# A change to a kernel

A Trainium2 kernel in raw Bass. Each change is traced through the code before it is run; then its result is given, and at the end why.

## The inputs

The reference program's inputs, by name, type and shape:

~~~text
x: float32 [8, 512, 512]
ctx_1024: float32 [8, 120, 512]
L0_xattn_Wk: float32 [512, 512]
L0_xattn_Wv: float32 [512, 512]
L0_xattn_bv: float32 [512]
L0_xattn_Wq: float32 [512, 512]
L0_xattn_bq: float32 [512]
L0_xattn_Wo: float32 [512, 512]
L0_xattn_bo: float32 [512]
L0_ffn_Wg: float32 [512, 8]
L0_ffn_bg: float32 [8]
L0_ffn_W1: float32 [8, 512, 512]
L0_ffn_b1: float32 [8, 512]
L0_ffn_W2: float32 [8, 512, 512]
L0_ffn_b2: float32 [8, 512]
~~~

## The kernel

This version passes the check below. Parts that the changes do not touch are left out, as marked.

~~~python
import concourse.bass as bass
from concourse import mybir
from contextlib import ExitStack
F32 = mybir.dt.float32
F16 = mybir.dt.float16
I32 = mybir.dt.int32
ALU = mybir.AluOpType
ACT = mybir.ActivationFunctionType
AX = mybir.AxisListType
P = 128
D = 512
C = D // P
B = 8
S = 512
K = 120
E = 8
T = B * S
EM = E + 1
EPS = 1e-5
SCALE = float(D) ** -0.5
NT = T // P
U = 8
G = 4
NTURN = NT // U
ROW = D + 4
SPAN = P + T
DUMMY = E * SPAN
NJ = (T + E * (P - 1)) // P
R = 8
LAG = 3
NE = 8
NEARLY_GROUPS = 4
NJL = NJ - NE
FIRST = NE + 3
NJTURN = (NJ - FIRST) // R
HI_ROW, LO_ROW = 64, 96
BIAS_ROWS = LO_ROW + E
BIAS_LO = 32
UP_BANK = (0, 2)
DOWN_BANK = (3, 6)
SPREAD_BANK = (4, 5, 7)
SPREADS = {5: (2, 1), 6: (2, 1), 7: (1, 1)}
POOL_UNITS = tuple(range(0, 8))
HIGH_AT = {8: (48,), 9: (49,), 12: (50,), 13: (51,), 16: (52,), 17: (53,), 18: (54,), 20: (55,), 21: (56,), 23: (57,),
           24: (58,), 25: (59,), 27: (60,), 28: (61,), 29: (62,), 30: (63,)}
LOW_AT = {10: (48, 49), 14: (50, 51), 18: (52, 53), 19: (54,), 22: (55, 56), 24: (57,), 25: (58,), 26: (59,), 28: (60,),
          29: (61,), 30: (62,), 31: (63,)}
OOB = T + 1
NW = 2 * C
WSCALE = 64.0
NEARLY = E - 2
GAP = 2
M = 2
NM = 4
def need(eng, sem, value):
    if not (isinstance(value, int) and value <= 0):
        eng.wait_ge(sem, value)
def wait_apart(eng, sem, value, waits):
    if isinstance(value, int):
        return need(eng, sem, value)
    eng.wait_ge(sem, value)
    eng.sem_inc(waits, 1)
class Count:
    def __init__(self, sem, base=0):
        self.sem, self.base, self.n = sem, base, 0
    def inc(self, ins):
        self.n += 1
        return ins.then_inc(self.sem, 1)
    @property
    def value(self):
        return self.base + self.n
class Slot:
    def __init__(self, base, turn=0):
        self.base, self.i = base, turn
    def __add__(self, n):
        return Slot(self.base + n, self.i)
    def __sub__(self, n):
        return Slot(self.base - n, self.i)
    @property
    def j(self):
        return self.i * R + self.base
    @property
    def buf(self):
        return self.base % R
    @property
    def turn(self):
        return self.i + self.base // R
    @property
    def half(self):
        return self.base % 2
    @property
    def pair(self):
        return self.i * (R // 2) + self.base // 2
    @property
    def real(self):
        return not isinstance(self.j, int) or 0 <= self.j < NJ
def early(t):
    return isinstance(t.j, int) and t.j < NE
def is_tile(t):
    return not isinstance(t, int) or 0 <= t < NT
def build(nc, x, ctx_in, Wk, Wv, bv, Wq, bq, Wo, bo, Wg, bg, W1, b1, W2, b2, out):
    x_rows = x.rearrange("b s d -> (b s) d")
    out_rows = out.rearrange("b s d -> (b s) d")
    routed = nc.dram_tensor("routed_rows", (E * SPAN + P, ROW), F32, kind="Internal").ap()
    hidden = nc.dram_tensor("hidden_blocks", (2 * C * P, P), F32, kind="Internal").ap()
    ctx = ExitStack()
    with ctx:
        def sb(name, shape, dt=F32):
            return ctx.enter_context(nc.sbuf_tensor(name, shape, dt))
        def sem(name):
            return ctx.enter_context(nc.semaphore(name))
# ... lines 112 to 129 left out
        before = sb("strictly_before", [P, P], F16)
# ... lines 131 to 135 left out
        first_pick = sb("first_pick_rank", [P, E])
        half = sb("minus_half", [P, NT])
        brow12 = sb("bias_rows", [3 * C, P])
        bcol = sb("bias_columns", [P, 3 * C])
# ... lines 140 to 218 left out
        def xn2_in_of(t):
            return xn2_early[t.half] if isinstance(t.j, int) and t.j < C else xn2_in[t.half]
        def hid_of(t):
            return hid_early if t.half and isinstance(t.j, int) and t.j < NE - 3 else hid[t.half]
        def hid_in_of(t):
            return hid_in_early if t.half and isinstance(t.j, int) and t.j < NE - 3 else hid_in[t.half]
        bank = [ctx.enter_context(nc.psum_tensor(f"bank{n}", [P, D], F32)) for n in range(8)]
        ranks = bank[1][:, 0:G * E]
# ... lines 227 to 247 left out
        pool_waits = sem("pool_waits_passed")
        sp_waits = sem("sync_waits_passed")
        pre_mm = sem("preparation_products")
        pre_act = sem("preparation_copies_act")
# ... lines 252 to 288 left out
        h_done = sem("hidden_done")
        hc_done = sem("hidden_copied")
        hw_in = [sem(f"hidden_written_{n}") for n in range(2)]
        hl_in = [sem(f"hidden_by_column_blocks_loaded_{n}") for n in range(2)]
        ht_done = sem("hidden_turned")
        g_done = sem("gelu_done")
# ... lines 295 to 299 left out
        NCONST = 17
        def shared(n):
            return n - sum(1 for m in POOL_UNITS if m < n)
        def split_by(eng, n):
            if n in POOL_UNITS:
                eng.wait_ge(pool_split, POOL_UNITS.index(n) + 1)
            else:
                eng.wait_ge(low_done, shared(n) + 1)
        jobs = []
        def job(eng, count=1):
            jobs.extend([eng] * count)
            return len(jobs) - count
        J_KQ = job("both", C)
        J_BIAS = job("dve")
        J_GSUM = job("dve")
        J_WOT = job("act", C)
        J_CTX = job("both", B)
        J_OV = job("both", C)
        J_U = job("act")
        J_WOG = job("act")
        J_KEYS = [job("act") for _ in range(C)]
        J_WVG = job("act")
        J_KEYS += [job("act") for _ in range(C)]
        J_VB = job("dve")
        J_VGB = job("dve")
        J_KB = job("act", 2)
        J_VG = job("dve")
        J_VAL = job("dve", B)
        NJOBS = len(jobs)
        def copies(who, n=NJOBS - 1):
            return sum(1 for w in jobs[:n + 1] if w in (who, "both"))
        def copied(eng, n):
            if jobs[n] != "both":
                eng.wait_ge(pre_act if jobs[n] == "act" else pre_dve, copies(jobs[n], n))
            else:
                eng.wait_ge(pre_dve, copies("dve", n))
        def each_step(eng, step, first, end, head=None):
            for n in range(first, FIRST):
                step(Slot(n))
            with eng.Fori(0, NJTURN) as i:
                if head is not None:
                    head(i)
                for q in range(R):
                    step(Slot(FIRST + q, i))
            for n in range(FIRST + R * NJTURN, end):
                step(Slot(n))
        block = ctx.enter_context(nc.Block())
        @block.sync
        def _(sp):
            def chunked(w):
                return w.rearrange("(c p) n -> p c n", p=P)
            def load_expert(e, loaded):
                for m, w in enumerate((W1, W2)):
                    sp.dma_start(wall[:, bass.ds((e * NW + m * C + GAP) * D, C * D)].rearrange("p (c n) -> p c n", c=C),
                                 w[bass.ds(e, 1)].rearrange("e (p c) n -> p (e c) n", c=C)).then_inc(loaded, 16)
            for c in range(C):
                sp.dma_start(wk_sb[:, c, :], chunked(Wk)[:, c, :]).then_inc(wkq_in[c], 16)
                sp.dma_start(wq_sb[:, c, :], chunked(Wq)[:, c, :]).then_inc(wkq_in[c], 16)
            def load_group(n):
                g = n % NM
                need(sp, stats1, M * (n - NM + 1))
                sp.dma_start(xm[:, M * g:M * (g + 1), :],
                             x_rows[P * M * n:P * M * (n + 1), :].rearrange("(t p) d -> p t d", p=P)).then_inc(xg_in[g], 16)
            sp.dma_start(wo_sb, chunked(Wo)).then_inc(ld["wo"], 16)
            for h in range(2):
                sp.dma_start(ctx_nat[0:K, 4 * h:4 * h + 4, :],
                             ctx_in[4 * h:4 * h + 4].rearrange("b k d -> k b d")).then_inc(ctx_half[h], 16)
            sp.dma_start(wv_sb, chunked(Wv)).then_inc(ld["wv"], 16)
            for n in range(NM):
                load_group(n)
            for n in range(NM, NT // M):
                if n % NM == 0 and n // NM <= NEARLY - 2:
                    load_expert(n // NM - 1, w_early[n // NM - 1])
                load_group(n)
            load_expert(3, w_early[3])
            sp.wait_ge(stats1, NT)
            load_expert(NEARLY - 2, w_early[NEARLY - 2])
            sp.wait_ge(pre_mm, J_WVG + 1)
            def load_x(t, u):
                need(sp, x1_done, 2 * t - 2 * U + 2)
                sp.dma_start(xs[:, u, :], x_rows[bass.ds(t * P, P), :]).then_inc(x_in[u], 16)
            for u in range(U):
                if u == C:
                    load_expert(NEARLY - 1, w_early[NEARLY - 1])
                    sp.wait_ge(pre_mm, NJOBS)
                    sp.wait_ge(pre_dve, copies("dve"))
                    sp.wait_ge(bias_parts, 2)
                    for row in (HI_ROW, LO_ROW):
                        sp.dma_start(b_stage[row:row + E, :], b2).then_inc(b_in, 16)
                load_x(u, u)
            load_expert(E - 2, w_late)
            with sp.Fori(1, NTURN - 1) as i:
                for u in range(U):
                    load_x(i * U + u, u)
            def load_last_x(u):
                sp.wait_ge(pv_done, G * xs2_batches[u])
                sp.dma_start(xs2[u], x_rows[(NT - U + u) * P:(NT - U + u + 1) * P, :]).then_inc(x_last_in[u], 16)
            def load_last_expert(u):
                sp.wait_ge(x1_done, 2 * (NT - 2 * U + u) + 2)
                w = (W1, W2)[u // C][E - 1].rearrange("(p c) n -> p c n", c=C)
                sp.dma_start(xs[:, u, :], w[:, u % C, :]).then_inc(w_last[u], 16)
            for u in range(U - 1):
                load_last_x(u)
            for u in range(C):
                load_last_expert(u)
            load_last_x(U - 1)
            for u in range(C, U):
                load_last_expert(u)
            sp.wait_ge(early_tabled, 4)
            def first_rows(j, n):
                return nc.values_load_multi_w_load_instructions(
                    table[0:1, 0, bass.ds(j, n)], engines=[mybir.EngineType.SP], min_val=0, max_val=DUMMY,
                    skip_runtime_bounds_check_because="the table holds rows of the spans or the dummy rows")[1]
            def load_rows(t, start):
                if early(t):
                    sp.wait_ge(x1_done, 2 * (NT - U + t.j) + 2)
                wait_apart(sp, out_sent[t.buf], 16 * t.turn, sp_waits)
                sp.dma_start(rrow[t.buf], routed[bass.ds(start, P), :]).then_inc(row_in[t.buf], 16)
            starts = dict(enumerate(first_rows(0, NE)))
            for u in range(U):
                sp.wait_ge(sent[u], 16 * ((NEARLY_GROUPS + 1 - u // G) // 2))
            sp.wait_ge(pad_out, 16 * (E + 1))
            def load_blocks(t, start):
                if isinstance(t.j, int) and t.j < 2:
                    sp.wait_ge(pv_done, G * ((b2_at + 2 * D - 1) // (2 * D) + 1))
                if isinstance(t.j, int) and t.j == C:
                    sp.wait_ge(tx_done, NT)
                wait_apart(sp, x2t_done, t.j - 1, sp_waits)
                for q in range(C):
                    sp.dma_start(xn2_in_of(t)[32 * q:32 * (q + 1), :].rearrange("j (a w) -> j a w", a=C),
                                 routed[bass.ds(start, P), P * q:P * (q + 1)].rearrange("(a j) w -> j a w", a=C))\
                        .then_inc(xn2_at[t.half], 16)
            for n in range(2):
                load_blocks(Slot(n), starts[n])
                load_rows(Slot(n), starts[n])
            def write_hidden(t):
                wait_apart(sp, hc_done, t.j + 1, sp_waits)
                sp.dma_start(hidden[P * C * t.half:P * C * (t.half + 1), :].rearrange("(q p) w -> p q w", q=C),
                             hid_of(t).rearrange("p (q w) -> p q w", q=C)).then_inc(hw_in[t.half], 16)
            def load_hidden(t):
                if isinstance(t.j, int) and t.j == 1:
                    sp.wait_ge(pv_done, G * ((b2_at + 4 * D - 1) // (2 * D) + 1))
                wait_apart(sp, hw_in[t.half], 16 * t.pair + 16, sp_waits)
                wait_apart(sp, ht_done, t.j - 1, sp_waits)
                sp.dma_start(hid_in_of(t), hidden[P * C * t.half:P * C * (t.half + 1), :]
                             .rearrange("(r a) w -> r (a w)", a=C)).then_inc(hl_in[t.half], 16)
            def late_ready():
                sp.wait_ge(tabled, 4)
                for u in range(U):
                    sp.wait_ge(sent[u], 16 * NTURN)
            def step(t):
                if t.real:
                    write_hidden(t)
                if isinstance(t.j, int) and t.j == NE - 4:
                    load_hidden(t)
                    late_ready()
                    starts.update(enumerate(first_rows(NE, FIRST + 4 - NE), NE))
                if isinstance(t.j, int) and t.j == FIRST + R * NJTURN:
                    starts.update(enumerate(first_rows(t.j + 3, NJ - t.j - 3), t.j + 3))
                if (t + 4).real:
                    load_blocks(t + 4, starts[(t + 4).base])
                if (t + 3).real and not (isinstance(t.j, int) and t.j < -1):
                    load_rows(t + 3, starts[(t + 3).base])
                if t.real and not (isinstance(t.j, int) and t.j == NE - 4):
                    load_hidden(t)
            def turn_rows(i):
                starts.update(enumerate(first_rows((Slot(FIRST + 3, i)).j, R + 1), FIRST + 3))
            each_step(sp, step, -2, NJ, turn_rows)
        @block.gpsimd
        def _(pool):
            seq = Count(pool_seq)
            def link(ins):
                seq.inc(ins)
                pool.wait_ge(pool_seq, seq.value)
            nc.gpsimd.memset(ones_f[:, :], 1.0).then_inc(consts, 1)
            nc.gpsimd.memset(ones_h[:, :], 1.0).then_inc(consts, 1)
            nc.gpsimd.memset(half[:, :], -0.5).then_inc(consts, 1)
            nc.gpsimd.memset(key_bias, 0.0).then_inc(consts, 1)
            nc.gpsimd.memset(bias_rows, 0.0).then_inc(consts, 1)
            nc.gpsimd.iota(seen[:, 0, :], pattern=[[SPAN // P, E]], base=1, channel_multiplier=0,
                           allow_small_or_imprecise_dtypes=True).then_inc(consts, 1)
            link(nc.gpsimd.memset(ident[:, :], 0.0))
            nc.gpsimd.affine_select(out=ident[:, :], in_=ident[:, :], compare_op=ALU.not_equal, fill=1.0, base=0,
                                    pattern=[[-1, P]], channel_multiplier=1).then_inc(consts, 1)
            link(nc.gpsimd.memset(before[:, :], 1.0))
            nc.gpsimd.affine_select(out=before[:, :], in_=before[:, :], compare_op=ALU.is_gt, fill=0.0, base=0,
                                    pattern=[[1, P]], channel_multiplier=-1).then_inc(consts, 1)
            nc.gpsimd.memset(b_split[:, :], 0.0).then_inc(consts, 1)
            link(nc.gpsimd.memset(expert_hot[:, :], 0.0))
            link(nc.gpsimd.affine_select(out=expert_hot[:, :], in_=expert_hot[:, :], compare_op=ALU.not_equal, fill=1.0,
                                         base=-HI_ROW, pattern=[[-1, E]], channel_multiplier=1))
            nc.gpsimd.affine_select(out=expert_hot[:, :], in_=expert_hot[:, :], compare_op=ALU.not_equal, fill=1.0,
                                    base=-LO_ROW, pattern=[[-1, E]], channel_multiplier=1).then_inc(consts, 1)
            nc.gpsimd.iota(base_row[:, :], pattern=[[SPAN, E]], base=P, channel_multiplier=0,
                           allow_small_or_imprecise_dtypes=True).then_inc(consts, 1)
            nc.gpsimd.iota(first_pick[:, :], pattern=[[-1, E]], base=E, channel_multiplier=0,
                           allow_small_or_imprecise_dtypes=True).then_inc(consts, 1)
            nc.gpsimd.iota(jota[:, :], pattern=[[1, NJ]], base=0, channel_multiplier=0,
                           allow_small_or_imprecise_dtypes=True).then_inc(consts, 1)
            nc.gpsimd.iota(negj[:, :], pattern=[[-P, NJ]], base=-P - DUMMY, channel_multiplier=0,
                           allow_small_or_imprecise_dtypes=True).then_inc(consts, 1)
            nc.gpsimd.memset(cum[:, :, :], 0.0).then_inc(consts, 1)
            nc.gpsimd.memset(wg_mid[:, :, E], -1.0 / D).then_inc(consts, 1)
            nc.gpsimd.iota(eota[:, :], pattern=[[1, E]], base=0, channel_multiplier=0,
                           allow_small_or_imprecise_dtypes=True).then_inc(consts, 1)
            link(nc.gpsimd.memset(pad_row, 0.0))
            link(nc.gpsimd.memset(pad_row[:, D + 2:D + 3].bitcast(I32), OOB))
            ids = rows[:, :, D + 2].bitcast(I32)
            def split(n):
                pool.wait_ge(w_early[n // NW], 32)
                if n >= GAP:
                    split_by(pool, n - GAP)
                src = wall[:, (n + GAP) * D:(n + GAP + 1) * D]
                hi, lo = (w_split[:, n * 2 * D + D * h:n * 2 * D + D * (h + 1)] for h in range(2))
                link(nc.gpsimd.tensor_scalar(src, src, WSCALE, 1.0, ALU.mult, ALU.mult))
                link(nc.gpsimd.tensor_scalar(hi, src, 1.0, 0.0, ALU.mult, ALU.add))
                nc.gpsimd.tensor_tensor(lo, src, hi, ALU.subtract).then_inc(pool_split, 1)
            for n in POOL_UNITS:
                split(n)
            pool.wait_ge(stats1, NT)
            link(nc.gpsimd.tensor_scalar(ve1[:, :], mv1[:, :, 1], EPS, 1.0, ALU.add, ALU.mult))
            link(nc.gpsimd.tensor_tensor(rstd1[:, :], ve1[:, :], half[:, :], ALU.pow))
            link(nc.gpsimd.tensor_scalar(negm1[:, :], mv1[:, :, 0], -1.0, 0.0, ALU.mult, ALU.add))
            nc.gpsimd.tensor_scalar(za[:, :].rearrange("p (t e) -> p t e", t=NT)[:, :, E], negm1[:, :], 1.0, 0.0, ALU.mult,
                                    ALU.add).then_inc(scal1, 1)
            nc.gpsimd.tensor_tensor(nmr1[:, :], negm1[:, :], rstd1[:, :], ALU.mult).then_inc(scal1, 1)
            nc.gpsimd.tensor_tensor(std1[:, :], ve1[:, :], rstd1[:, :], ALU.mult).then_inc(scal1, 1)
            for e in range(E + 1):
                pool.dma_start(routed[SPAN * e:SPAN * e + P, :], pad_row).then_inc(pad_out, 16)
            pool.wait_ge(pre_mm, NJOBS)
            pool.wait_ge(pre_dve, copies("dve"))
            link(nc.gpsimd.iota(ids, pattern=[[P, U]], base=0, channel_multiplier=1))
            def scale(c, n, g):
                gs = slice(G * g, G * (g + 1))
                wait_apart(pool, stats2, G * n + G, pool_waits)
                c.inc(nc.gpsimd.tensor_scalar(ve2[:, gs], sum_sq[:, gs], 1.0 / D, EPS, ALU.mult, ALU.add))
                wait_apart(pool, pool_seq, c.value, pool_waits)
                c.inc(nc.gpsimd.tensor_tensor(rows[:, gs, D + 1], ve2[:, gs], half[:, 0:G], ALU.pow))
                wait_apart(pool, pool_seq, c.value, pool_waits)
                c.inc(nc.gpsimd.tensor_scalar(rows[:, gs, D], z[:, gs, E], -1.0, 0.0, ALU.mult, ALU.add))
                c.inc(nc.gpsimd.tensor_scalar(negm2[:, gs], z[:, gs, E], 1.0, 0.0, ALU.mult, ALU.add))
                c.inc(nc.gpsimd.tensor_tensor(zs[:, :, :], z[:, gs, 0:E],
                                              rows[:, gs, D + 1].unsqueeze(2).to_broadcast([P, G, E]), ALU.mult))
                wait_apart(pool, pool_seq, c.value, pool_waits)
                nc.gpsimd.tensor_tensor(zl[:, :, :], zs[:, :, :], bg_bc[:, :].unsqueeze(1).to_broadcast([P, G, E]),
                                        ALU.add).then_inc(scal2, 1)
                c.inc(nc.gpsimd.tensor_tensor(rows[:, gs, D + 3], ve2[:, gs], rows[:, gs, D + 1], ALU.mult))
                for j in range(G * g, G * (g + 1)):
                    c.inc(nc.gpsimd.tensor_scalar(rows[:, j, 0:D], rows[:, j, 0:D], negm2[:, j:j + 1],
                                                  rows[:, j, D + 1:D + 2], ALU.add, ALU.mult))
                wait_apart(pool, pool_seq, c.value, pool_waits)
            def route(n, g):
                wait_apart(pool, slotted, n + 1, pool_waits)
                for j in range(G * g, G * (g + 1)):
                    pool.indirect_dma_start(routed, bass.IndirectOffsetOnAxis(ap=slot_i[:, j:j + 1], axis=0),
                                            rows[:, j, :], None).then_inc(sent[j], 16)
            def renumber(c, i, g):
                gs = slice(G * g, G * (g + 1))
                for j in range(G * g, G * (g + 1)):
                    wait_apart(pool, sent[j], i * 16 + 16, pool_waits)
                c.inc(nc.gpsimd.tensor_scalar(ids[:, gs], ids[:, gs], float(P * U), 1.0, ALU.add, ALU.mult))
                wait_apart(pool, pool_seq, c.value, pool_waits)
            pool.wait_ge(ld["bg"], 16)
            pool.wait_ge(consts, NCONST)
            pool.wait_ge(b_in, 32)
            for row in (HI_ROW, LO_ROW):
                nc.gpsimd.tensor_scalar(b_split[row:row + E, :], b_stage[row:row + E, :], WSCALE, 1.0, ALU.mult, ALU.mult)\
                    .then_inc(b_high, 1)
# ... lines 568 to 581 left out
            def send(t):
                wait_apart(pool, out_done, t.j + 1, pool_waits)
                ids_of = bass.IndirectOffsetOnAxis(ap=rrow[t.buf][:, D + 2:D + 3].bitcast(I32), axis=0)
                pool.indirect_dma_start(out_rows, ids_of, rrow[t.buf][:, 0:D], None, bounds_check=T - 1,
                                        oob_is_err=False).then_inc(out_sent[t.buf], 16)
            def step(t):
                if t.real:
                    if isinstance(t.j, int) and t.j == NE:
                        pool.wait_ge(bc_done, E)
                    residual(t)
                if (t - 4).real:
                    if t.base == FIRST + 1:
                        for r in range(R):
                            pool.wait_ge(out_sent[r], 16)
                    send(t - 4)
# ... lines 597 to 607 left out
        def _(act):
# ... lines 609 to 614 left out
            def copy(n, dst, src, scale=1.0):
                assert jobs[n] in ("act", "both")
                act.wait_ge(pre_mm, n + 1)
                nc.scalar.activation(dst, src, ACT.Copy, scale=scale).then_inc(pre_act, 1)
            def high(n):
                if n >= GAP:
                    split_by(act, n - GAP)
                nc.scalar.activation(w_split[:, bass.ds(n * 2 * D, D)], wall[:, bass.ds((n + GAP) * D, D)],
                                     ACT.Copy, scale=WSCALE).then_inc(high_done, 1)
            for k in range(C):
                n = J_KQ + k
                copy(n, kq[:, 0, k, :], bank[n % 8][:, :], WSCALE)
            for k in range(C):
                n = J_WOT + k
                copy(n, woT[:, k, :], bank[n % 8][:, :])
            for b in range(B):
                n = J_CTX + b
                copy(n, ctxT[:, 0, :, K * b:K * (b + 1)], bank[n % 8][:, 0:C * K].rearrange("p (c s) -> p c s", c=C))
            act.dma_start(bo_bc, bo.partition_broadcast(P)).then_inc(ld["bo"], 16)
            act.dma_start(bg_bc[:, :], bg.partition_broadcast(P)).then_inc(ld["bg"], 16)
            for k in range(C):
                n = J_OV + k
                copy(n, ov[:, 0, k, :], bank[n % 8][:, :], WSCALE)
                if k == C - 1:
                    n = J_U
                    copy(n, row_weights[:, :, 0], bank[n % 8][:, 0:C], SCALE)
                    n = J_WOG
                    copy(n, wo_gate[:, :, :], bank[n % 8][:, 0:C * EM].rearrange("p (c e) -> p c e", c=C))
            for m in range(2 * C):
                if m == C:
                    n = J_WVG
                    copy(n, row_weights[:, :, 1:1 + EM], bank[n % 8][:, 0:C * EM].rearrange("p (c e) -> p c e", c=C))
                    act.wait_ge(pre_act, copies("act", J_WVG))
                    nc.scalar.activation(row_split[:, 0, :, :], row_weights[:, :, :], ACT.Copy, scale=WSCALE)\
                        .then_inc(rows_split, 1)
                n = J_KEYS[m]
                c, h = m // 2, m % 2
                dst = kvb[:, 4 * h:4 * h + 4, 0, P * c:P * c + K]
                copy(n, dst, bank[n % 8][:, 0:4 * K].rearrange("p (b k) -> p b k", b=4), SCALE / WSCALE)
                if m % C == 0:
                    act.wait_ge(w_early[1 + m // C], 32)
                for q in range(2):
                    high(NW + 2 * m + q)
            act.wait_ge(consts, NCONST)
            for h in range(2):
                n = J_KB + h
                copy(n, key_bias.rearrange("o (b k) -> o b k", b=B)[:, 4 * h:4 * h + 4, 0:K],
                     bank[n % 8][0:1 + EM, 0:4 * K].rearrange("p (b k) -> p b k", b=4), 1.0 / WSCALE)
            act.wait_ge(pre_act, copies("act", J_KB + 1))
            nc.scalar.activation(bias_rows[0:1, :], key_bias[0:1, :], ACT.Copy).then_inc(bias_parts, 1)
            def high_of(e):
                act.wait_ge(w_early[e], 32)
                for n in range(e * NW, (e + 1) * NW):
                    high(n)
            high_of(NEARLY - 3)
            high_of(NEARLY - 2)
            def normalise(t, j, turn):
                last = isinstance(t, int) and t >= NT - U
                act.wait_ge(x_last_in[j] if last else x_in[j], 16 if last else turn * 16 + 16)
                need(act, tx_done, t - 1)
                src = xs2[j] if last else xs[:, j, :]
                nc.scalar.activation(xn_of[t % 2], src, ACT.Identity, bias=nmr1[:, bass.ds(t, 1)],
                                     scale=rstd1[:, bass.ds(t, 1)]).then_inc(xn_ready, 1)
            def xT(t, j):
                act.wait_ge(tx_done, t + 1)
                need(act, s_done, t - 1)
                nc.scalar.activation(xnT[j % 2], bank[0][:, :].rearrange("p (c t) -> p c t", c=C),
                                     ACT.Copy).then_inc(xT_done, 1)
            def exp(t, j):
                act.wait_ge(s_read, 2 * t + 2)
                need(act, pt_done, t - 1)
                nc.scalar.activation(prob[j % 2], bank[2 + j % 2][:, 0:K], ACT.Exp, bias=negmax[:, j:j + 1],
                                     accum_out=rowsum[:, j:j + 1]).then_inc(exp_done, 1)
            def spread(t, j):
                act.wait_ge(x1_done, 2 * t + 2)
                need(act, stats2, t)
                nc.scalar.activation(squares[:, :], rows[:, j, 0:D], ACT.Square, bias=z[:, j, E:EM],
                                     accum_out=sum_sq[:, j:j + 1]).then_inc(stats2, 1)
            def step(k, j, turn):
                if is_tile(k):
                    xT(k, j)
                if is_tile(k - 4) and (j - 4) % G == G - 1:
                    spread(k - 4, (j - 4) % U)
                if is_tile(k + 2):
                    normalise(k + 2, (j + 2) % U, turn + (j + 2) // U)
                if is_tile(k - 1):
                    exp(k - 1, (j - 1) % U)
                if is_tile(k - 4) and (j - 4) % G < G - 1:
                    spread(k - 4, (j - 4) % U)
            act.wait_ge(scal1, 3)
            step(-2, U - 2, -1)
            act.wait_ge(pre_mm, J_VG + 1)
            act.wait_ge(bias_parts, 2)
            step(-1, U - 1, -1)
            high_of(NEARLY - 1)
            act.wait_ge(pre_mm, NJOBS)
            for k in range(0, NT):
                step(k, k % U, k // U)
                for n in HIGH_AT.get(k, ()):
                    if n == NEARLY * NW:
                        act.wait_ge(w_late, 32)
                    if n >= (E - 1) * NW:
                        act.wait_ge(w_last[n % NW], 16)
                    high(n)
            def x2_high(t):
                act.wait_ge(x2t_done, t.j + 1)
                if isinstance(t.j, int) and t.j < 2:
                    act.wait_ge(low_done, shared(E * NW - 1 + t.j))
                need(act, h_done, t.j - 1)
                nc.scalar.activation(x2T[t.half][:, 0:C, :], xn2_turned.rearrange("p (c t) -> p c t", c=C),
                                     ACT.Copy).then_inc(x2h_done, 1)
            def copy_hidden(t):
                act.wait_ge(h_done, t.j + 1)
                if isinstance(t.j, int) and t.j == 1:
                    act.wait_ge(pv_done, G * ((b2_at + 5 * D - 1) // (2 * D) + 1))
                need(act, hw_in[t.half], 16 * t.pair)
                nc.scalar.activation(hid_of(t), bank[UP_BANK[t.half]][:, :], ACT.Copy, scale=1.0 / WSCALE).then_inc(hc_done, 1)
            def gelu(t):
                ex = act.value_load(table[0:1, 3, bass.ds(t.j, 1)], min_val=0, max_val=(E - 1) * C)
                act.wait_ge(ht_done, t.j + 1)
                for c in range(C):
                    nc.scalar.activation(hid_turned[:, P * c:P * (c + 1)], hid_turned[:, P * c:P * (c + 1)], ACT.Gelu,
                                         bias=b1_cols[:, :, :].rearrange("p e c -> p (e c)")[:, bass.ds(ex + c, 1)])\
                        .then_inc(g_done, 1)
            def g_high(t):
                act.wait_ge(g_done, C * t.j + C)
                need(act, y_done, t.j - 1)
                nc.scalar.activation(gelT[t.half][:, 0:C, :], hid_turned.rearrange("p (c t) -> p c t", c=C),
                                     ACT.Copy).then_inc(gh_done, 1)
            def copy_bias(n):
                act.wait_ge(bc_mm, n + 1)
                nc.scalar.activation(kv[:, b2_at + D * n:b2_at + D * (n + 1)], bank[SPREAD_BANK[n % 3]][:, :], ACT.Copy,
                                     scale=1.0 / WSCALE).then_inc(bc_done, 1)
            def step_of(t):
                if isinstance(t.j, int) and t.j == NE - 3:
                    act.wait_ge(tabled, 4)
                    for u in range(U):
                        act.wait_ge(sent[u], 16 * NTURN)
                if t.real:
                    copy_hidden(t)
                if (t - 2).real:
                    gelu(t - 2)
                    g_high(t - 2)
                if (t + 2).real:
                    x2_high(t + 2)
                if isinstance(t.j, int) and t.j in SPREADS:
                    first = sum(sum(SPREADS[k]) for k in SPREADS if k < t.j)
                    for n in range(sum(SPREADS[t.j])):
                        copy_bias(first + n)
            x2_high(Slot(0))
            step(NT, 0, NTURN)
            nc.scalar.activation(gelu_warm[:, :], half[:, 0:1], ACT.Gelu)
            x2_high(Slot(1))
            step(NT + 1, 1, NTURN)
            copy_hidden(Slot(0))
            x2_high(Slot(2))
            step(NT + 2, 2, NTURN)
            x2_high(Slot(3))
            copy_hidden(Slot(1))
            step(NT + 3, 3, NTURN)
            copy_hidden(Slot(2))
            x2_high(Slot(4))
            act.wait_ge(b1_in, 16)
            act.wait_ge(early_tabled, 4)
            gelu(Slot(0))
            g_high(Slot(0))
            each_step(act, step_of, 3, NJ + 2)
        @block.vector
        def _(dve):
            seq = Count(dve_seq)
            def link(ins):
                seq.inc(ins)
                dve.wait_ge(dve_seq, seq.value)
            def ready(n):
                assert jobs[n] == "dve"
                dve.wait_ge(pre_mm, n + 1)
            def low_part(n, a, src, scale=1.0):
                assert jobs[n] == "both"
                dve.wait_ge(pre_act, copies("act", n))
                nc.vector.scalar_tensor_tensor(a[1], src, scale, a[0], ALU.mult, ALU.subtract).then_inc(pre_dve, 1)
            def moments_of_x(n):
                dve.wait_ge(xg_in[n % NM], 16 * (n // NM + 1))
                for u in range(M):
                    seq.inc(nc.vector.bn_stats(stats[:, u, :], xm[:, M * (n % NM) + u, :]))
                dve.wait_ge(dve_seq, seq.value)
                for u in range(M):
                    nc.vector.bn_aggr(mv1[:, M * n + u, :], stats[:, u, :]).then_inc(stats1, 1)
                dve.wait_ge(stats1, M * (n + 1))
            for k in range(C):
                n = J_KQ + k
                low_part(n, [kq[:, h, k, :] for h in range(2)], bank[n % 8][:, :], WSCALE)
            n = J_BIAS
            ready(n)
            nc.vector.tensor_copy(bcol[:, :], bank[n % 8][:, 0:3 * C]).then_inc(pre_dve, 1)
            dve.wait_ge(pre_dve, copies("dve", J_BIAS))
            n = J_GSUM
            ready(n)
            dve.wait_ge(ld["wg"], 16)
            nc.vector.scalar_tensor_tensor(wg_mid[:, :, 0:E], bank[n % 8][:, 0:E].unsqueeze(1).to_broadcast([P, C, E]),
                                           -1.0 / D, wg_sb[:, :, :], ALU.mult, ALU.add).then_inc(pre_dve, 1)
            for b in range(B):
                n = J_CTX + b
                low_part(n, [ctxT[:, h, :, K * b:K * (b + 1)] for h in range(2)],
                     bank[n % 8][:, 0:C * K].rearrange("p (c s) -> p c s", c=C))
            def low(n):
                dve.wait_ge(high_done, shared(n) + 1)
                nc.vector.scalar_tensor_tensor(w_split[:, bass.ds(n * 2 * D + D, D)], wall[:, bass.ds((n + GAP) * D, D)],
                                               WSCALE, w_split[:, bass.ds(n * 2 * D, D)], ALU.mult,
                                               ALU.subtract).then_inc(low_done, 1)
            for n in range(0, NT // M):
                moments_of_x(n)
                if n == 3:
                    dve.wait_ge(pre_mm, J_CTX + B)
                    link(nc.vector.tensor_copy(bv_bc, bcol[:, C:2 * C].unsqueeze(2).to_broadcast([P, C, P])))
                    link(nc.vector.tensor_copy(bo_cb, bcol[:, 2 * C:3 * C].unsqueeze(2).to_broadcast([P, C, P])))
                if 3 <= n < 3 + C:
                    k = n - 3
                    low_part(J_OV + k, [ov[:, h, k, :] for h in range(2)], bank[(J_OV + k) % 8][:, :], WSCALE)
            for n in range(NW, 3 * NW):
                low(n)
                if n == NW + 9:
                    dve.wait_ge(rows_split, 1)
                    nc.vector.scalar_tensor_tensor(row_split[:, 1, :, :], row_weights[:, :, :], WSCALE,
                                                   row_split[:, 0, :, :], ALU.mult, ALU.subtract)\
                        .then_inc(rows_split, 1)
            for c in range(C):
                link(nc.vector.tensor_copy(kvb[:, :, 0, P * c + K:P * (c + 1)],
                                           wg_mid[:, c:c + 1, 0:E].to_broadcast([P, B, E])))
            n = J_VB
            ready(n)
            dve.wait_ge(ld["bo"], 16)
            nc.vector.tensor_tensor(val_bias, bank[n % 8][:, :], bo_bc, ALU.add).then_inc(pre_dve, 1)
            n = J_VGB
# ... lines 848 to 870 left out
                def link(ins):
                    c.inc(ins)
                    dve.wait_ge(dve_seq, c.value)
                def over_e(a):
                    return a.unsqueeze(2).to_broadcast([P, G, E])
                def over_t(a):
                    return a.unsqueeze(1).to_broadcast([P, G, E])
# ... lines 878 to 886 left out
                def link(ins):
                    c.inc(ins)
                    dve.wait_ge(dve_seq, c.value)
# ... lines 890 to 897 left out
            def read_scores(t, j):
                dve.wait_ge(s_done, t + 1)
                nc.vector.tensor_scalar(za[:, bass.ds(t * EM, E)], bank[2 + j % 2][:, K:P], std1[:, bass.ds(t, 1)], None,
                                        ALU.mult).then_inc(s_read, 1)
                nc.vector.tensor_reduce(negmax[:, j:j + 1], bank[2 + j % 2][:, 0:K], AX.X, ALU.max,
                                        negate=True).then_inc(s_read, 1)
            def pT(t, j):
                dve.wait_ge(pt_done, t + 1)
                need(dve, pv_done, t - 1)
                nc.vector.tensor_copy(probT[j % 2], bank[4 + j % 2][0:K, 0:P]).then_inc(pT_done, 1)
            def mixed(c, t, j, turn):
                dve.wait_ge(exp_done, t + 1)
                c.inc(nc.vector.reciprocal(rinv[:, j:j + 1], rowsum[:, j:j + 1]))
                dve.wait_ge(dve_seq, c.value)
                dve.wait_ge(pv_done, t + 1)
                nc.vector.scalar_tensor_tensor(z[:, j, :], bank[4 + j % 2][:, P:P + EM], rinv[:, j:j + 1],
                                               za[:, bass.ds(t * EM, EM)], ALU.mult, ALU.add).then_inc(x1_done, 1)
                need(dve, sent[j], 16 * turn)
                x_of = xs2[j] if isinstance(t, int) and t >= NT - U else xs[:, j, :]
                nc.vector.scalar_tensor_tensor(rows[:, j, 0:D], bank[6 + j % 2][:, :], rinv[:, j:j + 1],
                                               x_of, ALU.mult, ALU.add).then_inc(x1_done, 1)
            def step(c, k, j, turn):
                if j % G == 2 and is_tile(k - 10) and k < NT:
                    place(c, 2 * turn + (j - 10) // G, (j - 10) // G % 2)
                if j % G == 1 and k > NT:
                    place(c, 2 * turn + (j - 9) // G, (j - 9) // G % 2)
                if is_tile(k - 1):
                    read_scores(k - 1, (j - 1) % U)
                if is_tile(k - 2):
                    pT(k - 2, (j - 2) % U)
                if is_tile(k - 3):
                    mixed(c, k - 3, (j - 3) % U, turn if j >= 3 else turn - 1)
                if j % G == 0 and is_tile(k - 8):
                    pick_experts(c, 2 * turn + (j - 8) // G, (j - 8) // G % 2)
            def x2_turn(t):
                dve.wait_ge(xn2_at[t.half], 16 * C * t.pair + 16 * C)
                need(dve, x2h_done, t.j)
                need(dve, x2l_done, t.j)
                nc.vector.transpose(xn2_turned.rearrange("p (c a j) -> p a c j", c=C, a=C),
                                    xn2_in_of(t).rearrange("p (a i c) -> p a c i", a=C, c=C)).then_inc(x2t_done, 1)
            def x2_low(t):
                dve.wait_ge(x2h_done, t.j + 1)
                nc.vector.tensor_tensor(x2T[t.half][:, C:2 * C, :], xn2_turned.rearrange("p (c t) -> p c t", c=C),
                                        x2T[t.half][:, 0:C, :], ALU.subtract).then_inc(x2l_done, 1)
            c = seq
            def summed(a):
                for s, sh in enumerate((1, 2, 4)):
                    link(nc.vector.tensor_tensor(a[:, s + 1, 4:], a[:, s, 4:], a[:, s, 4 - sh:4 - sh + E], ALU.add))
            def early_counts():
                dve.wait_ge(early_counted, 1)
                end_row = early_ends
                link(nc.vector.tensor_tensor(ti[:, :], end_row, base_row[:, :], ALU.subtract))
                link(nc.vector.tensor_single_scalar(ti[:, :], ti[:, :], P.bit_length() - 1, ALU.arith_shift_right))
                link(nc.vector.tensor_copy(cum[:, 0, 4:], ti[:, :]))
                summed(cum)
                link(nc.vector.tensor_tensor(vrow[:, :], cum[:, 3, 4:], cum[:, 0, 4:], ALU.subtract))
                link(nc.vector.tensor_single_scalar(early_q[:, :], vrow[:, :], float(NE), ALU.min))
                link(nc.vector.scalar_tensor_tensor(early_q[:, :], cum[:, 3, 4:], float(NE), early_q[:, :], ALU.min,
                                                    ALU.subtract))
                link(nc.vector.scalar_tensor_tensor(vrow[:, :], vrow[:, :], -float(P), base_row[:, :], ALU.mult, ALU.add))
# ... lines 958 to 995 left out
            def h_turn(t):
                dve.wait_ge(hl_in[t.half], 16 * t.pair + 16)
                need(dve, gl_done, t.j)
                nc.vector.transpose(hid_turned.rearrange("p (c j a) -> p a c j", c=C, a=C),
                                    hid_in_of(t).rearrange("p (a i c) -> p a c i", a=C, c=C)).then_inc(ht_done, 1)
            def g_low(t):
                dve.wait_ge(gh_done, t.j + 1)
                nc.vector.tensor_tensor(gelT[t.half][:, C:2 * C, :], hid_turned.rearrange("p (c t) -> p c t", c=C),
                                        gelT[t.half][:, 0:C, :], ALU.subtract).then_inc(gl_done, 1)
            def finish(t):
                dve.wait_ge(y_done, t.j + 1)
                dve.wait_ge(res_ready, t.j + 1)
                nc.vector.scalar_tensor_tensor(rrow[t.buf][:, 0:D], bank[DOWN_BANK[t.half]][:, :], 1.0 / WSCALE,
                                               rrow[t.buf][:, 0:D], ALU.mult, ALU.add).then_inc(out_done, 1)
            step(c, NT, 0, NTURN)
# ... lines 1011 to 1053 left out
            def step(t):
                if (t - 4).real:
                    finish(t - 4)
                if (t - 2).real:
                    g_low(t - 2)
                if (t - 1).real:
                    h_turn(t - 1)
                if (t + 2).real:
                    x2_low(t + 2)
                if (t + 3).real:
                    x2_turn(t + 3)
            each_step(dve, step, 4, NJ + 4)
        @block.tensor
        def _(pe):
            mm = nc.tensor.matmul
            PARTS = ((0, 0), (0, 1), (1, 0))
            def free(n):
                if n >= 8:
                    copied(pe, n - 8)
# ... lines 1073 to 1105 left out
            def small(n, i, w, cols, width):
                k, e = i // C, i % C
                return mm(bank[n % 8][:, width * k:width * (k + 1)], w[:, e, P * k:P * (k + 1)], cols[e],
                          start=(e == 0), stop=(e == C - 1))
# ... lines 1110 to 1194 left out
            def transpose_x(t, j):
                pe.wait_ge(xn_ready, t + 1)
                need(pe, xT_done, t)
                for c in range(C):
                    last = nc.tensor.transpose(bank[0][:, P * c:P * (c + 1)], xn_of[t % 2][:, P * c:P * (c + 1)],
                                               ident[:, :])
                last.then_inc(tx_done, 1)
            def scores(t, j, b):
                pe.wait_ge(xT_done, t + 1)
                for c in range(C):
                    mm(bank[2 + j % 2][:, 0:P], xnT[j % 2][:, c, :], kv[:, bass.ds(b * (2 * D) + c * P, P)],
                       start=(c == 0), stop=False)
                mm(bank[2 + j % 2][:, 0:P], ones_h[0:BIAS_LO + 1, :], bias_rows[:, bass.ds(b * P, P)],
                   start=False, stop=True).then_inc(s_done, 1)
            def transpose_p(t, j):
                pe.wait_ge(exp_done, t + 1)
                need(pe, x1_done, 2 * t - 3)
                nc.tensor.transpose(bank[4 + j % 2][0:K, 0:P], prob[j % 2], ident[:, :]).then_inc(pt_done, 1)
            def mix(t, j, b):
                pe.wait_ge(pT_done, t + 1)
                need(pe, x1_done, 2 * t - 2)
                mm(bank[4 + j % 2][:, P:P + EM], probT[j % 2], val_gate[:, bass.ds(b * EM, EM)], start=True, stop=True)
                mm(bank[6 + j % 2][:, :], probT[j % 2], kv[0:K, bass.ds(b * (2 * D) + D, D)], start=True, stop=True)\
                    .then_inc(pv_done, 1)
            def rank(n, g):
                pe.wait_ge(picked, n + 1)
                o = ranks
                mm(o, before[:, :], pick[:, :, :].rearrange("p t e -> p (t e)"), start=True, stop=False)
                for q in range(G - 1):
                    mm(ranks[:, E * (q + 1):E * G], ones_h[:, :], pick[:, q:q + 1, :].to_broadcast([P, G - 1 - q, E]),
                       start=False, stop=False)
                mm(o, ones_h[:, :], seen[:, g:g + 1, :].to_broadcast([P, G, E]), start=False, stop=True)\
                    .then_inc(ranked, 1)
            def step(k, j, turn):
                if is_tile(k):
                    transpose_x(k, j)
                if is_tile(k - 1):
                    scores(k - 1, (j - 1) % U, 2 * turn + (j - 1) // G)
                if is_tile(k - 2):
                    transpose_p(k - 2, (j - 2) % U)
                if is_tile(k - 3):
                    mix(k - 3, (j - 3) % U, 2 * turn + (j - 3) // G)
                if j % G == 1 and is_tile(k - 9) and k < NT:
                    rank(2 * turn + (j - 9) // G, (j - 9) // G % 2)
# ... lines 1239 to 1246 left out
            def spread_row(o, hot, last=False):
                return mm(o, hot, b_split[:, :], start=True, stop=last)
            def hot_of(e):
                return expert_hot[:, bass.ds(e, 1)].to_broadcast([BIAS_ROWS, P])
            def product(o, a, first, begun=False):
                for c in range(C):
                    for h in range(2):
                        mm(o, a[:, c, :], w_split[:, bass.ds(first + (2 * c + h) * D, D)],
                           start=(c == 0 and h == 0 and not begun), stop=False)
                for c in range(C):
                    last = mm(o, a[:, C + c, :], w_split[:, bass.ds(first + 2 * c * D, D)], start=False, stop=(c == C - 1))
                return last
            def up(t, ex):
                need(pe, hc_done, t.j - 1)
                pe.wait_ge(x2l_done, t.j + 1)
                product(bank[UP_BANK[t.half]][:, :], x2T[t.half], ex).then_inc(h_done, 1)
            def down(t, ex, hot=None):
                need(pe, out_done, t.j - 1)
                if early(t):
                    spread_row(bank[DOWN_BANK[t.half]][:, :], hot)
                pe.wait_ge(gl_done, t.j + 1)
                product(bank[DOWN_BANK[t.half]][:, :], gelT[t.half], ex + C * 2 * D, early(t)).then_inc(y_done, 1)
            def spread_bias(n):
                need(pe, bc_done, n - 2)
                spread_row(bank[SPREAD_BANK[n % 3]][:, :], expert_hot[:, n:n + 1].to_broadcast([BIAS_ROWS, P]),
                           True).then_inc(bc_mm, 1)
            def experts(j, n):
                return nc.values_load_multi_w_load_instructions(
                    table[0:1, 1, bass.ds(j, n)], engines=[mybir.EngineType.PE], min_val=0,
                    max_val=(E - 1) * NW * 2 * D,
                    skip_runtime_bounds_check_because="the table is made from expert numbers held to E - 1")[1]
            def steps(first, n, carried=None):
                if carried is None:
                    ex = experts(first.j, n + LAG)
                else:
                    ex = carried + experts((first + LAG).j, n)
                for q in range(n):
                    t = first + LAG + q
                    up(t, ex[q + LAG])
                    down(t - LAG, ex[q])
                return ex[n:]
            def early_experts(j, n):
                return (experts(j, n), nc.values_load_multi_w_load_instructions(
                    early_ex[0:1, j:j + n], engines=[mybir.EngineType.PE], min_val=0, max_val=E - 1,
                    skip_runtime_bounds_check_because="the table is made from expert numbers held to E - 1")[1])
            def up_early(n, ex):
                up(Slot(n), ex[0][n % C])
            def down_early(n, ex):
                down(Slot(n), ex[0][n % C], hot_of(ex[1][n % C]))
# ... lines 1296 to 1345 left out
_INS = ["x", "ctx_1024", "L0_xattn_Wk", "L0_xattn_Wv", "L0_xattn_bv", "L0_xattn_Wq", "L0_xattn_bq", "L0_xattn_Wo",
        "L0_xattn_bo", "L0_ffn_Wg", "L0_ffn_bg", "L0_ffn_W1", "L0_ffn_b1", "L0_ffn_W2", "L0_ffn_b2"]
def kernel(**inputs):
# ... lines 1349 to 1353 left out
    for name in _INS:
        a = np.ascontiguousarray(inputs[name])
        arrays[f"in_{name}"] = a
        args.append(nc.dram_tensor(f"in_{name}", a.shape, mybir.dt.from_np(a.dtype), kind="ExternalInput").ap())
    args.append(nc.dram_tensor("out_x", (B, S, D), F32, kind="ExternalOutput").ap())
# ... lines 1359 to 1362 left out
~~~

## The check

Each version is built for the chip and then run in the instruction-level simulator with its race detector on. The run must end, and the outputs must be finite and agree with the reference within bounds. A version can fail by a data race, a semaphore race, a deadlock, NaN or inf, wrong values, a read of memory that it has not written, or a refusal by the build. The simulator fills memory that was never written with NaN and refuses most reads of bytes that still belong to an earlier tile. The race detector takes semaphore waits and drains, with what follows from them, as order. Queue order serves between TensorE's matmuls and transposes, except in the row-tile case below; on another engine it does not order a compute instruction's write after an earlier compute instruction's read, whatever the distance. It also counts as data races, when nothing orders them, two engines on one PSUM bank and 32-partition quadrant, reads included; two matmuls from different row tiles of one tiling mode into one bank and quadrant; and two Pool instructions in which different Q7 cores both read or both write the same 16 partitions, the cores being counted from each operand's start partition. A wait on an engine's compute instruction covers its earlier compute instructions. Most reads of SBUF or PSUM bytes last written under another tensor's name are refused, padding included.

## Change 1, to the kernel above

~~~diff
--- before.py
+++ after.py
@@ -432,10 +432,6 @@
             for n in range(2):
                 load_blocks(Slot(n), starts[n])
                 load_rows(Slot(n), starts[n])
-            def write_hidden(t):
-                wait_apart(sp, hc_done, t.j + 1, sp_waits)
-                sp.dma_start(hidden[P * C * t.half:P * C * (t.half + 1), :].rearrange("(q p) w -> p q w", q=C),
-                             hid_of(t).rearrange("p (q w) -> p q w", q=C)).then_inc(hw_in[t.half], 16)
             def load_hidden(t):
                 if isinstance(t.j, int) and t.j == 1:
                     sp.wait_ge(pv_done, G * ((b2_at + 4 * D - 1) // (2 * D) + 1))
@@ -448,8 +444,6 @@
                 for u in range(U):
                     sp.wait_ge(sent[u], 16 * NTURN)
             def step(t):
-                if t.real:
-                    write_hidden(t)
                 if isinstance(t.j, int) and t.j == NE - 4:
                     load_hidden(t)
                     late_ready()
@@ -729,6 +723,10 @@
                     act.wait_ge(pv_done, G * ((b2_at + 5 * D - 1) // (2 * D) + 1))
                 need(act, hw_in[t.half], 16 * t.pair)
                 nc.scalar.activation(hid_of(t), bank[UP_BANK[t.half]][:, :], ACT.Copy, scale=1.0 / WSCALE).then_inc(hc_done, 1)
+                need(act, hl_in[t.half], 16 * t.pair)
+                act.wait_ge(hc_done, t.j + 1)
+                act.dma_start(hidden[P * C * t.half:P * C * (t.half + 1), :].rearrange("(q p) w -> p q w", q=C),
+                              hid_of(t).rearrange("p (q w) -> p q w", q=C)).then_inc(hw_in[t.half], 16)
             def gelu(t):
                 ex = act.value_load(table[0:1, 3, bass.ds(t.j, 1)], min_val=0, max_val=(E - 1) * C)
                 act.wait_ge(ht_done, t.j + 1)
~~~

### Trace

1. Hunks in order.
- Hunk 1 removes `write_hidden` from the sync queue, and with it the sync wait on `hc_done`.
- Hunk 2 removes its call from the sync `step`.
- Hunk 3 adds to ACT's `copy_hidden` a wait on `hl_in[half]` for `16 * t.pair`, a wait on `hc_done` for `t.j + 1`, and the same DMA from `hid_of(t)` to `hidden`, incrementing `hw_in[half]`.

2. Operands. The source is an SBUF tile and the destination is DRAM, both F32, with the same views as before. The Trainium skill (DMA: Bandwidth & Descriptors) lists plain copies from SP or ACT as HWDGE. No cast occurs and both addresses are static, so the operands are legal.

3. Is the source written before the DMA reads it? The Copy increments `hc_done`, then `act.wait_ge(hc_done, t.j + 1)` runs. For t=0 the value is 1, for t=11 it is 12, for t=38 it is 39. Queue order is not relied on. Closed by that wait.

4. Is the source overwritten early? `need(act, hw_in[t.half], 16 * t.pair)` precedes each Copy. For t=2 it is 16 (write 0), for t=19 it is 144 (nine odd writes, 1 to 17), and for t=38 it is 304 (nineteen even writes, 0 to 36). Loop slots give `pair = 4i + base//2`: i=1, base 11 gives 9. The counts match.

5. Does `hid_early` change use safely? It serves t=1 and 3. ACT's `copy_bias` writes kv from `b2_at`, three blocks at step 5, three at step 6, two at step 7. Allocation lines are omitted, but write 3 is finished before ACT leaves `copy_hidden(5)`, which waits for `hw_in[1]` at 32. Load 3 is covered by `gelu(3)` at step 5, waiting for `ht_done` 4. No new exposure.

6. DRAM reuse: does write t overwrite the half while load t-2 reads it? ACT waits for `hl_in[half]` at `16 * pair`: none at t=0 or 1, 16 at t=2, 144 at t=19, 304 at t=38. Those are all earlier loads of that half. Read after write is held by sync's `hw_in` wait at `16 * pair + 16`. Both directions are ordered across queues.

7. Could different increments meet a wait? Write t+2 cannot issue until load t is complete, so sync's `hw_in` wait for t sees no later increments. Load t needs write t, so ACT's `hl_in` wait sees at most `16 * pair`. Load t+2 needs `ht_done` at t+1, after DVE consumed load t's completion. One DMA is in flight per semaphore, as the Trainium skill asks.

8. First trips for a cycle. `copy_hidden(2)` now needs load 0. Sync step 0 reaches it through `load_blocks(4)` (`x2t_done` 3, `tx_done` 32) and `load_rows(3)` (`x1_done` 56). ACT has already passed `x2_high(3)`, which needed `x2t_done` 4, and `spread(31)`, which needed `x1_done` 64. `copy_hidden(3)` needs load 1: sync step 1 wants `x2t_done` 4, already met. `copy_hidden(4)` needs load 2, whose `load_blocks(6)` wants 5, while `x2_high(5)` already saw 6.

9. Sync step 4 runs `load_hidden(4)` before `late_ready`. It needs write 4, issued in ACT step 4 before ACT's own `tabled` wait at 5. `copy_hidden(5)` needs only load 3, whose sync step requires `x2t_done` 6 and `ht_done` 2. No cycle shows.

10. Middle trip t=20: ACT needs load 18. Sync step 18 wants `x2t_done` 21 (DVE step 17), `out_sent` for tile 13 (finish in DVE step 17), and `ht_done` 17 (`h_turn(16)`, DVE step 17). DVE step 17 needs ACT no further than step 17. The last, t=38, needs load 36 likewise. The wait points backward each time.

11. What did the removed sync wait also protect? `load_blocks` has its `x2t_done` wait and, at tile 4, `tx_done`; `load_rows` has `out_sent` and early `x1_done`; `load_hidden` inherits ACT's position through `hw_in`. For tile 4, `x2t_done` 3 implies `x2h_done` 2, hence ACT past `exp(31)`. Buffer allocations are in lines left out, so any further alias cannot be decided.

12. Do register waits before an ACT DMA differ from `wait_apart`? ACT already uses register values in `need` and `wait_ge`, though before activations. The Trainium skill does not say how `wait_apart` matters; the printed lines show no ordering lost.

13. Forecast: no fault follows from the printed lines. The riskiest new access is the ACT-issued DRAM write over the half that load t-2 read; the `hl_in` wait closes it. Residual doubt lies with hidden aliases that leaned on sync's `hc_done` wait, and with the unseparated register wait before the DMA. A pass is expected.

Verdict before the run: it passes the check (chance of passing: 80 in 100).

### Result

The version passed the check. It also gave the right result on a Trainium2 chip.

## Why change 1 passed

A near version failed with a data race:

~~~text
RaceCondition: Single-core race (core 0)
WRITE(hidden_blocks) without proper synchronization with prior op READ(hidden_blocks) that updates hidden_by_column_blocks_loaded_0 to 16, but this WRITE only waited on hidden_by_column_blocks_loaded_0 >= 0. Both are SDMA packets (numbered per (queue, engine) ring, over the whole run, in the order their producers registered them): prior is packets on HWDGE queue of SP (qSPDynamicHW) engines 0,1,2,3,4,5,6,7,8,9,10,11,12,13,14,15 (#108 on engine 0); current is packets on HWDGE queue of Activation (qActDynamicHW) engines 0,1,2,3,4,5,6,7,8,9,10,11,12,13,14,15 (#9 on engine 0): different DMA queues [cut]
[cut]
~~~

From that version to this one:

~~~diff
--- before.py
+++ after.py
@@ -724,4 +724,5 @@
                 need(act, hw_in[t.half], 16 * t.pair)
                 nc.scalar.activation(hid_of(t), bank[UP_BANK[t.half]][:, :], ACT.Copy, scale=1.0 / WSCALE).then_inc(hc_done, 1)
+                need(act, hl_in[t.half], 16 * t.pair)
                 act.wait_ge(hc_done, t.j + 1)
                 act.dma_start(hidden[P * C * t.half:P * C * (t.half + 1), :].rearrange("(q p) w -> p q w", q=C),
~~~

Moving `write_hidden` to ACT puts two users of one `hidden` half on different queues. Write t refills the half that load t-2 reads. `need(act, hl_in[t.half], 16 * t.pair)` makes ACT wait for that load: 16 at t=2, 144 at t=19, 304 at t=38. In the other direction, sync waits on `hw_in` for `16 * t.pair + 16`.

The near version lacks only that `need`. Its message names a READ of `hidden_blocks` taking `hidden_by_column_blocks_loaded_0` to 16, and a WRITE that waited for only 0, on `qSPDynamicHW` and `qActDynamicHW`. That is load 0, and by tile order most likely write 2. `hc_done` cannot stand in: `x2_low(t)`, needed by `up(t)`, follows `h_turn(t-3)` in the DVE step, not `h_turn(t-2)`.

Before the change, load t-2 and write t were both issued on the sync queue. The DMA skill page states that, within one queue of one engine, an earlier descriptor has finished reading when a later one completes. That likely protected the pair there; the message's "different DMA queues" fits. The deciding rule comes from the message and that page: across queues, queue order does not order them, and a wait on the earlier DMA's completion semaphore does.

The trace in hindsight. Step 6 decided it, naming the half, load t-2 and the `hl_in` values 16, 144 and 304, which recount correctly; step 7 rightly adds that one DMA per semaphore is in flight. Steps 8 to 10 found no cycle, and the pass agrees. Step 11 listed what the removed sync wait protected but did not mention the shared queue that likely ordered write t after load t-2 before the change. Steps 5 and 11 rested partly on left-out allocation lines. The simulator run settles the doubts about hidden aliases and about the plain register wait before the DMA for that check; the chip result was also right.

To carry over. When a DMA moves from the sync queue to the ACT queue, check every DMA that stayed behind and touches the same DRAM bytes, and find a completion-semaphore wait for the write after the earlier read as well as for the read after the write.
